# A change to a kernel

A Trainium2 kernel in raw Bass. Each change is traced through the code before it is run; then its result is given, and at the end why.

## The inputs

From the reference program:

~~~python
kernel_name = 'mk_perceiver_d2_seqx_r2_0c2e60'
~~~

The reference program's inputs, by name, type and shape:

~~~text
x: float32 [4, 128, 512]
ctx_1024: float32 [4, 2048, 512]
L0_xattn_Wq: float32 [512, 512]
L0_xattn_bq: float32 [512]
L0_xattn_Wk: float32 [512, 512]
L0_xattn_bk: float32 [512]
L0_xattn_Wv: float32 [512, 512]
L0_xattn_bv: float32 [512]
L0_xattn_Wo: float32 [512, 512]
L0_xattn_bo: float32 [512]
L0_attn_W_in: float32 [2320, 512]
L0_attn_conv_w: float32 [1280, 4]
L0_attn_conv_b: float32 [1280]
L0_attn_dt_bias: float32 [16]
L0_attn_A_log: float32 [16]
L0_attn_D_param: float32 [16]
L0_attn_norm_w: float32 [1024]
L0_attn_W_out: float32 [512, 1024]
L0_ffn_gate_w: float32 [8, 512]
L0_ffn_gate_b: float32 [8]
L0_ffn_expert_bias: float32 [8]
L0_ffn_w1: float32 [8, 512, 2048]
L0_ffn_b1: float32 [8, 2048]
L0_ffn_w2: float32 [8, 2048, 512]
L0_ffn_b2: float32 [8, 512]
L1_xattn_w_q: float32 [512, 512]
L1_xattn_b_q: float32 [512]
L1_xattn_w_kv: float32 [512, 1024]
L1_xattn_b_kv: float32 [1024]
L1_xattn_w_out: float32 [512, 512]
L1_xattn_b_out: float32 [512]
L1_attn_Wq: float32 [512, 512]
L1_attn_bq: float32 [512]
L1_attn_Wk: float32 [512, 512]
L1_attn_bk: float32 [512]
L1_attn_Wv: float32 [512, 512]
L1_attn_bv: float32 [512]
L1_attn_Wo: float32 [512, 512]
L1_attn_bo: float32 [512]
L1_ffn_gate_w: float32 [8, 512]
L1_ffn_w_gate: float32 [8, 256, 512]
L1_ffn_w_up: float32 [8, 256, 512]
L1_ffn_w_down: float32 [8, 512, 256]
~~~

## The kernel

This version passes the check below. Parts that the changes do not touch are left out, as marked.

~~~python
from contextlib import ExitStack
import math
import concourse.bass as bass
from concourse import mybir
F32 = mybir.dt.float32
ALU = mybir.AluOpType
ACT = mybir.ActivationFunctionType
AX = mybir.AxisListType
P = 128
B = 4
T = B * P
D = 512
KD = D // P
Z = 2048
ZB = 512
NZB = Z // ZB
ZC = Z // P
H = 16
DK = D // H
G = H // 4
# ... lines 21 to 25 left out
E = 8
# ... lines 27 to 30 left out
MASK = 1.0e12
# ... lines 32 to 48 left out
class Tiles:
# ... lines 50 to 52 left out
        self.number, self.reader, self.count = {}, {}, {}
# ... lines 54 to 62 left out
    def wait_free(self, pe, key):
        n = self.number[key] - self.banks
        if n >= 0:
            old = self.keys[n]
            pe.wait_ge(self.read[self.reader[old]], self.count[old])
    def wait_ready(self, eng, key):
        eng.wait_ge(self.ready, self.number[key] + 1)
    def wait_read(self, eng, key):
        eng.wait_ge(self.read[self.reader[key]], self.count[key])
    def signal(self, key):
        return self.read[self.reader[key]]
def build(nc, a, out):
    ctx = ExitStack()
    with ctx:
        def sb(name, shape):
            return ctx.enter_context(nc.sbuf_tensor(name, shape, F32))
        def sem(name):
            return ctx.enter_context(nc.semaphore(name))
        F32R = mybir.dt.float32r
        def overlay(name, at, shape, dt=F32):
            size = 4 * math.prod(shape[1:])
            assert at + size <= OVERLAY, name
            return nc.alloc_sbuf_tensor_at(name, shape, dt, offset=overlay_at + at)
        X = sb("X", [P, B, D])
        xn = sb("xn", [P, B, D])
        cols = sb("cols", [P, NCOL])
# ... lines 89 to 97 stand in the diff
        mv = sb("mv", [P, B, 2])
        small = sb("small", [P, 8, B])
        gat = sb("gat", [P, 6, B * E])
        topv = sb("topv", [P, 4, B])
        onehot = sb("onehot", [P, B, E])
        choice = sb("choice", [P, B, E])
        csum_blk = sb("csum_blk", [P, B * NZB, KD])
        csum = sb("csum", [P, KD, B])
# ... lines 106 to 133 stand in the diff
        rows = overlay("rows", 144 * KB, [P, NROW])
# ... lines 135 to 140 stand in the diff
            v = arena[0:dt_p, at * 512:at * 512 + n]
            if len(shape) == 2:
                v = v.rearrange("p (a b) -> p a b", a=shape[0])
# ... lines 144 to 175 left out
        vt = part(44, B, D)
# ... lines 177 to 187 left out
        ps = ctx.enter_context(nc.psum_tensor("ps", [P, 8, 512], F32))
# ... lines 189 to 192 left out
        consts_made = sem("consts_made")
# ... lines 194 to 203 left out
        s3 = [sem("s3_ready"), sem("s3_act"), sem("s3_dve")]
        ctx_loaded = sem("ctx_loaded")
        ctx_split = sem("ctx_split")
# ... lines 207 to 228 stand in the diff
        wo0_loaded = sem("wo0_loaded")
        rows_loaded = sem("rows_loaded")
        wB_loaded = sem("wB_loaded")
# ... lines 232 to 308 left out
        plan3 += [(("gate1", b), "dve") for b in range(B)] + [("choiceT", "act")]
        tiles3 = Tiles(s3, plan3)
# ... lines 311 to 316 stand in the diff
            def wait_in_loop(semaphore, value):
                sp.wait_ge(semaphore, value)
                sp.sem_inc(sp_waited, 1)
            sp.dma_start(X[:], a["x"].rearrange("b p d -> p b d")).then_inc(x_loaded, 16)
# ... lines 321 to 355 stand in the diff
            sp.wait_ge(o_written, B * G + 2)
            sp.dma_start(rows[:], a["rows"]).then_inc(rows_loaded, 16)
            sp.wait_ge(tiles2.ready, tiles2.number[("mo", B - 1)] + 1)
            sp.wait_ge(tiles2.read["dve"], tiles2.count[("mo", B - 1)])
            sp.dma_start(b2, a["b2"]).then_inc(b2_loaded, 16)
# ... lines 361 to 367 left out
            sp.wait_ge(quarter_done, 4 * E + NW)
            sp.wait_ge(y_added, E + 1)
            sp.dma_start(ctx_head, a["ctx_head"]).then_inc(wDE_loaded, 16)
            for dst, src in ((wqA, "wqA"), (wkA, "wkA"), (wvA, "wvA"), (woA, "woA"),
                             (wqB, "wqB"), (wkB, "wkB"), (wvB, "wvB"), (woB, "woB")):
                sp.dma_start(dst, a[src]).then_inc(wDE_loaded, 16)
            sp.wait_ge(tiles3.ready, tiles3.number[("o3", B - 1)] + 1)
            sp.wait_ge(tiles3.ready, tiles3.number[("o4", B - 1)] + 1)
            with sp.Fori(0, E // 2) as i:
                for n in range(2):
                    wait_in_loop(expert_done, i * 2 + n + 1)
                    for dst, src in ((wg[n], "wg"), (wu[n], "wu"), (wd[n], "wd")):
                        sp.dma_start(dst, a[src][bass.ds(i * 2 + n, 1)].rearrange("o p k f -> (o p) k f"))\
                          .then_inc(wF_loaded[n], 16)
            sp.wait_ge(y_added, E + 1 + B)
            sp.dma_start(out.rearrange("b p d -> p b d"), X[:]).then_inc(stored, 16)
# ... lines 384 to 457 stand in the diff
        @block.scalar
        def _(act):
            steps = [0]
            def step(ins):
                steps[0] += 1
                ins.then_inc(act_step, 1)
                act.wait_ge(act_step, steps[0])
# ... lines 465 to 468 left out
            def turn_read(tiles, st, dst):
                for b in range(B):
                    tiles.wait_ready(act, (st, "turn", b))
                    act.activation(dst[:, :, b * P:(b + 1) * P],
                                   ps[:, tiles.bank((st, "turn", b))].rearrange("p (k t) -> p k t", k=KD),
                                   ACT.Copy).then_inc(tiles.read["act"], 1)
# ... lines 475 to 487 stand in the diff
                act.wait_ge(turned, 4 * s + 4)
                for c in range(2):
                    act.activation(probs[:, c * 1024:(c + 1) * 1024],
# ... lines 491 to 523 stand in the diff
            act.wait_ge(pad_zero, 1)
            preb = pre.rearrange("p m (b t) -> p m b t", b=B)
            for m in range(CB):
                tiles2.wait_ready(act, ("xbc", m))
                act.activation(preb[:, m, :, TAPS - 1:], ps[:, tiles2.bank(("xbc", m))].rearrange("p (b t) -> p b t", b=B),
                               ACT.Copy).then_inc(tiles2.read["act"], 1)
# ... lines 530 to 546 left out
            for b in range(B):
                for f in range(2):
                    tiles2.wait_ready(act, ("xt", b, f))
                    act.activation(xtok[:, b, f * 512:(f + 1) * 512], ps[:, tiles2.bank(("xt", b, f))],
                                   ACT.Copy).then_inc(tiles2.read["act"], 1)
# ... lines 552 to 560 left out
            act.sem_inc(sq_ready, 1)
# ... lines 562 to 564 left out
            for b in range(B):
                for f in range(2):
                    tiles2.wait_ready(act, ("gturn", b, f))
                    act.activation(gT[:, 4 * f:4 * f + 4, b * P:(b + 1) * P],
                                   ps[:, tiles2.bank(("gturn", b, f))].rearrange("p (k t) -> p k t", k=4),
                                   ACT.Copy).then_inc(tiles2.read["act"], 1)
# ... lines 571 to 582 left out
            def small_attention(st, norm, kbias, wait_w):
# ... lines 584 to 595 left out
                for b in range(B):
                    for g in range(G):
                        n = b * G + g
                        base = 0 if st == "3" else B * G
# ... lines 600 to 622 left out
            act.activation(choiceT[:], ps[0:E, tiles3.bank("choiceT")], ACT.Copy).then_inc(tiles3.read["act"], 1)
# ... lines 624 to 630 left out
        def _(dve):
            steps = [0]
            def step(ins):
                steps[0] += 1
                ins.then_inc(dve_step, 1)
                dve.wait_ge(dve_step, steps[0])
# ... lines 637 to 644 left out
            def layernorm(n):
# ... lines 646 to 651 left out
                dve.tensor_scalar(small[:, 0], mv[:, :, 1], EPS, None, ALU.add).then_inc(var_ready[n], 1)
                dve.wait_ge(rstd_guess[n], 1)
                newton(small[:, 0], small[:, 1], small[:, 2])
                for b in range(B):
                    dve.tensor_scalar(xn[:, b], X[:, b], mv[:, b, 0:1], small[:, 1, b:b + 1],
                                      ALU.subtract, ALU.mult).then_inc(xn_ready[n], 1)
            def add_output(tiles, st, bias=None):
                if bias is not None:
                    for b in range(B):
                        ins = dve.tensor_tensor(X[:, b], X[:, b], row(bias), ALU.add)
                    step(ins)
                for b in range(B):
                    tiles.wait_ready(dve, (st, b))
# ... lines 665 to 671 stand in the diff
            for m in range(G):
                tiles1.wait_ready(dve, ("q0", m))
                dve.tensor_scalar(xn[:, :, m * P:(m + 1) * P],
# ... lines 675 to 694 stand in the diff
                    ins = dve.tensor_reduce(negmax[:, i % 2, 1 + c:2 + c], ps[:, 2 * c:2 * c + 2], AX.XY, ALU.max)
                ins.then_inc(max_part, 1)
# ... lines 697 to 755 stand in the diff
                tiles2.wait_ready(dve, ("dt", b))
                dve.tensor_tensor(dts[:, 0, b * H:(b + 1) * H], ps[:, tiles2.bank(("dt", b)), 0:H],
                                  row("dt_bias"), ALU.add).then_inc(tiles2.read["dve"], 1)
# ... lines 759 to 762 left out
            dve.tensor_scalar(dts[:, 3], dts[:, 2], 1.0, None, ALU.add).then_inc(dt_in, 1)
# ... lines 764 to 777 left out
            for n, (b, f) in enumerate([(b, f) for b in range(B) for f in range(2)]):
                dve.wait_ge(z_sig, n + 1)
                dve.tensor_tensor(zsil[:, b, f * 512:(f + 1) * 512], ps[:, tiles2.bank(("z", b, f))],
                                  sig[:, n % 4], ALU.mult).then_inc(tiles2.read["dve"], 1)
            preb = pre.rearrange("p m (b t) -> p m b t", b=B)
            def silu(m):
                dve.wait_ge(conv_sig, m + 1)
                dve.tensor_tensor(conv[:, m], conv[:, m], sig[:, m % 4], ALU.mult).then_inc(conv_ready, 1)
            for m in range(CB):
# ... lines 787 to 793 left out
                dve.tensor_scalar(cm, cm, col("conv_b", m), None, ALU.add).then_inc(conv_acc, 1)
# ... lines 795 to 848 left out
            def gating(tiles, st, bias):
                for b in range(B):
                    tiles.wait_ready(dve, (st, b))
                    o = slice(b * E, (b + 1) * E)
                    src = ps[:, tiles.bank((st, b)), 0:E]
# ... lines 854 to 892 left out
            def small_attention(st, norm, qbias, vbias, obias):
# ... lines 894 to 909 left out
                base = 0 if st == "3" else B * G
                for b in range(B):
                    for g in range(G):
                        n = b * G + g
                        tiles3.wait_ready(dve, ("s" + st, b, g))
                        src = ps[:, tiles3.bank(("s" + st, b, g))]
# ... lines 916 to 936 left out
                    src = ps[:, tiles3.bank(("pv" + st, b))]
# ... lines 938 to 965 left out
            dve.sem_inc(choice_ready, 1)
# ... lines 967 to 969 left out
            dve.sem_inc(choice_ready, 1)
            tiles3.wait_read(dve, "choiceT")
            with dve.Fori(0, E // 2) as i:
                for n in range(2):
# ... lines 974 to 980 left out
                    for m in range(IB):
                        dve.wait_ge(g_sig, i * 4 + n * 2 + m + 1)
                        dve.tensor_tensor(huF[n][:, m], ps[:, m], sgF[n][:, m], ALU.mult).then_inc(hu_step, 1)
                        dve.wait_ge(hu_step, i * 4 + n * 2 + m + 1)
                        dve.wait_ge(gu_tile, i * 8 + n * 4 + m * 2 + 2)
                        dve.tensor_tensor(huF[n][:, m], huF[n][:, m], ps[:, 2], ALU.mult).then_inc(hu_ready, 1)
# ... lines 987 to 990 left out
        def _(pe):
            def turn(tiles, st, src, wait):
# ... lines 993 to 1005 left out
            def by_token(tiles, key, xT, b, w, lo, hi, chunks=KD):
                tiles.wait_free(pe, key)
                for k in range(chunks):
# ... lines 1009 to 1019 stand in the diff
            pe.sem_inc(y_added, 1)
# ... lines 1021 to 1027 stand in the diff
            for m in range(G):
                by_channel(tiles1, ("q0", m), wq0, m, xnT0)
            tiles1.wait_read(pe, ("q0", G - 1))
            def three(out, a_hi, a_lo, b_hi, b_lo, first, last):
# ... lines 1032 to 1123 stand in the diff
            for b in range(B):
                by_token(tiles2, ("o0", b), xnT, b, wo0, 0, D)
# ... lines 1126 to 1214 left out
            def small_attention(st, norm, wq, wk, wv, wo, kvT):
# ... lines 1216 to 1237 left out
                base = 0 if st == "3" else B * G
# ... lines 1239 to 1308 left out
def _chunks(w):
    i, o = w.shape
    return w.reshape(i // 128, 128, o).transpose(1, 0, 2)
def kernel(**inputs):
# ... lines 1313 to 1317 left out
    kvw, kvb = v["L1_xattn_w_kv"], v["L1_xattn_b_kv"]
    ctx = v["ctx_1024"]
    w_in = v["L0_attn_W_in"].T
# ... lines 1321 to 1331 stand in the diff
        "w_zdt": _chunks(np.concatenate([w_in[:, :DI], w_in[:, d_dt:]], axis=1)),
        "w_out": _chunks(v["L0_attn_W_out"].T),
        "w1": v["L0_ffn_w1"].reshape(E, KD, P, 4, FQ).transpose(0, 3, 2, 1, 4),
# ... lines 1335 to 1363 left out
~~~

## The check

Each version is built for the chip and then run in the instruction-level simulator with its race detector on. The run must end, and the outputs must be finite and agree with the reference within bounds. A version can fail by a data race, a semaphore race, a deadlock, NaN or inf, wrong values, a read of memory that it has not written, or a refusal by the build. The simulator fills memory that was never written with NaN and refuses most reads of bytes that still belong to an earlier tile.

## Change 1, to the kernel above

~~~diff
--- before.py
+++ after.py
@@ -89,9 +89,6 @@
         bv0 = sb("bv0", [P, D])
         heads_of = sb("heads_of", [P, 4])
         ident = sb("ident", [P, P])
-        upper = sb("upper", [P, P])
-        later = sb("later", [P, P])
-        causal = sb("causal", [P, 4, P])
         ones8 = sb("ones8", [E, P])
         ramp8 = sb("ramp8", [P, E])
         stats = sb("stats", [P, B, 6])
@@ -106,28 +103,26 @@
         negmax = sb("negmax", [P, 2, 4])
         rsum = sb("rsum", [P, 2, 4, 2])
         osum = sb("osum", [P, 3, 4])
-        obuf = sb("obuf", [P, P])
         rinv = sb("rinv", [P, 4, H])
         KB = 1024
-        OVERLAY = 178 * KB
+        OVERLAY = 184 * KB
         overlay_at = -(-nc.sbuf_base // 32) * 32
         sb("fence", [P, (OVERLAY + 32) // 4])
-        ctx_raw = overlay("ctx_raw", 0, [P, KD, ZB])
-        ctx_hi = overlay("ctx_hi", 8 * KB, [P, NZB, KD, ZB], F32R)
-        ctx_lo = overlay("ctx_lo", 40 * KB, [P, NZB, KD, ZB], F32R)
-        KT_hi = [overlay(f"KT_hi{n}", (72 + 16 * n) * KB, [P, Z], F32R) for n in range(2)]
-        KT_lo = [overlay(f"KT_lo{n}", (80 + 16 * n) * KB, [P, Z], F32R) for n in range(2)]
-        V = [overlay(f"V{n}", (104 + 16 * n) * KB, [P, ZC, 2, P], F32R) for n in range(2)]
-        xnT0 = overlay("xnT0", 120 * KB, [P, KD, T])
-        wq0 = overlay("wq0", 128 * KB, [P, KD, D])
-        probs = overlay("probs", 136 * KB, [P, Z])
-        probsT = overlay("probsT", 144 * KB, [P, 2, 2, 4, P], F32R)
-        w_raw = overlay("w_raw", 152 * KB, [P, 2 * KD, P])
-        w_hi = overlay("w_hi", 156 * KB, [P, 2, 2 * KD, P], F32R)
-        w_lo = overlay("w_lo", 164 * KB, [P, 2, 2 * KD, P], F32R)
-        q_heads = overlay("q_heads", 172 * KB, [P, 4, P])
-        q_hi = overlay("q_hi", 174 * KB, [P, 4, P], F32R)
-        q_lo = overlay("q_lo", 176 * KB, [P, 4, P], F32R)
+        ctx_raw = overlay("ctx_raw", 0, [P, KD // 2, ZB])
+        ctx_hi = overlay("ctx_hi", 4 * KB, [P, NZB, KD, ZB], F32R)
+        ctx_lo = overlay("ctx_lo", 36 * KB, [P, NZB, KD, ZB], F32R)
+        KT_hi = [overlay(f"KT_hi{n}", (68 + 16 * n) * KB, [P, Z], F32R) for n in range(2)]
+        KT_lo = [overlay(f"KT_lo{n}", (76 + 16 * n) * KB, [P, Z], F32R) for n in range(2)]
+        w_raw = overlay("w_raw", 84 * KB, [P, 2, KD, D])
+        V = [overlay(f"V{n}", (100 + 16 * n) * KB, [P, ZC, 2 * P]) for n in range(2)]
+        xnT0 = overlay("xnT0", 116 * KB, [P, KD, T])
+        wq0 = overlay("wq0", 124 * KB, [P, KD, D])
+        probs = overlay("probs", 132 * KB, [P, Z])
+        probsT = overlay("probsT", 140 * KB, [P, 4, 4, P])
+        w_hi = overlay("w_hi", 148 * KB, [P, 2, KD, D], F32R)
+        w_lo = overlay("w_lo", 164 * KB, [P, 2, KD, D], F32R)
+        q_hi = overlay("q_hi", 180 * KB, [P, 4, P], F32R)
+        q_lo = overlay("q_lo", 182 * KB, [P, 4, P], F32R)
         ARENA = 136 * 256
         arena = overlay("arena", 0, [P, ARENA])
         xnT = overlay("xnT", 136 * KB, [P, KD, T])
@@ -135,6 +130,9 @@
         choiceT = overlay("choiceT", 165 * KB, [E, T])
         choiceE = overlay("choiceE", 167 * KB, [E, 2, T])
         dts = overlay("dts", 171 * KB, [P, 10, B * H])
+        causal = overlay("causal", 174 * KB, [P, 4, P])
+        upper = overlay("upper", 176 * KB, [P, P])
+        later = overlay("later", 177 * KB, [P, P])
         def part(at, *shape, dt_p=P):
             n = math.prod(shape)
             assert at * 512 + n <= ARENA, (at, shape)
@@ -207,22 +205,22 @@
         ctx_summed = sem("ctx_summed")
         w_loaded = sem("w_loaded")
         w_split = sem("w_split")
+        masks_made = sem("masks_made")
         pool_step = sem("pool_step")
         q_ready = sem("q_ready")
-        q_masked = sem("q_masked")
         q_hi_made = sem("q_hi_made")
+        q_rest_made = sem("q_rest_made")
         w_hi_made = sem("w_hi_made")
         ctx_hi_made = sem("ctx_hi_made")
         kv_tile = sem("kv_tile")
         kv_hi = sem("kv_hi")
-        kv_lo = sem("kv_lo")
+        kv_read = sem("kv_read")
         scores_ready = sem("scores_ready")
         max_part = sem("max_part")
         max_ready = sem("max_ready")
         probs_ready = sem("probs_ready")
         turned = sem("turned")
-        probsT_hi = sem("probsT_hi")
-        probsT_lo = sem("probsT_lo")
+        probsT_read = {"act": sem("probsT_act"), "dve": sem("probsT_dve")}
         pv_done = sem("pv_done")
         norm_step = sem("norm_step")
         o_written = sem("o_written")
@@ -311,6 +309,13 @@
         SM = 0.5
         QSCALE = 1.0 / math.sqrt(DK)
         NORMS = ["n0", "n1", "n2", "n3", "n4", "n5"]
+        def value_tiles(i):
+            i = i % H
+            return ([i], 1) if i < 8 else ([], 0) if i < 12 else ([2 * i - 24, 2 * i - 23], 0)
+        PROLOGUE = NZB + ZC // 2
+        def tiles_before(i):
+            return sum(1 + len(value_tiles(n)[0]) for n in range(i))
+        assert tiles_before(H) == 2 * H
         block = ctx.enter_context(nc.Block())
         @block.sync
         def _(sp):
@@ -321,35 +326,20 @@
             sp.dma_start(cols[:], a["cols"]).then_inc(consts_loaded, 16)
             sp.dma_start(bv0[:], a["bv0"]).then_inc(consts_loaded, 16)
             sp.dma_start(wq0[:], a["wq0"]).then_inc(w0_loaded, 16)
-            def load_weights(n, group):
-                if n is not None:
-                    wait_in_loop(w_split, n)
-                sp.dma_start(w_raw[:], a["w_kv0"][group]).then_inc(w_loaded, 16)
-            def load_context(m, batch, j):
-                if m is not None:
+            sp.dma_start(w_raw[:], a["w_kv0"]).then_inc(w_loaded, 16)
+            for m in range(2 * NZB):
+                if m >= 1:
+                    sp.wait_ge(ctx_split, m)
+                    sp.wait_ge(ctx_summed, m)
+                sp.dma_start(ctx_raw[:], a["ctxT"][0, m // 2, m % 2]).then_inc(ctx_loaded, 16)
+            with sp.Fori(0, B - 1) as b:
+                for n in range(2 * NZB):
+                    m = b * 2 * NZB + (2 * NZB + n)
                     wait_in_loop(ctx_split, m)
                     wait_in_loop(ctx_summed, m)
-                sp.dma_start(ctx_raw[:], a["ctxT"][batch, j]).then_inc(ctx_loaded, 16)
-            load_weights(None, 0)
-            load_context(None, 0, 0)
-            load_weights(1, 1)
-            for j in range(1, NZB):
-                load_context(j, 0, j)
-            def loads(b, last):
-                for g in range(G):
-                    if not last or g < 2:
-                        load_weights(b * G + (g + 2), (g + 2) % G)
-                    if g >= 1 and not last:
-                        for j in ([0] if g == 1 else [1, 2, 3] if g == 2 else []):
-                            m = b * NZB + (NZB + j)
-                            wait_in_loop(ctx_split, m)
-                            wait_in_loop(ctx_summed, m)
-                            sp.dma_start(ctx_raw[:], a["ctxT"][bass.ds(b + 1, 1), j].rearrange("o p k z -> (o p) k z"))\
-                              .then_inc(ctx_loaded, 16)
-            with sp.Fori(0, B - 1) as b:
-                loads(b, False)
-            loads(B - 1, True)
-            sp.wait_ge(kv_tile, 2 * NZB * G * B)
+                    sp.dma_start(ctx_raw[:], a["ctxT"][bass.ds(b + 1, 1), n // 2, n % 2]
+                                 .rearrange("o p k z -> (o p) k z")).then_inc(ctx_loaded, 16)
+            sp.wait_ge(kv_tile, PROLOGUE + 2 * H * B - 12)
             sp.dma_start(wo0, a["wo0"]).then_inc(wo0_loaded, 16)
             for dst, src in ((w_xbc, "w_xbc"), (w_zdt, "w_zdt"), (w_out, "w_out")):
                 sp.dma_start(dst, a[src]).then_inc(wB_loaded, 16)
@@ -384,74 +374,74 @@
             sp.wait_ge(stored, 16)
         @block.gpsimd
         def _(pool):
-            pool.memset(ident[:], 0.0).then_inc(consts_made, 1)
-            pool.memset(upper[:], 1.0).then_inc(consts_made, 1)
-            pool.memset(later[:], 1.0).then_inc(consts_made, 1)
-            pool.memset(causal[:], 0.0).then_inc(consts_made, 1)
+            def near_diagonal(m, start, keep, fill, pattern, channel, made, count):
+                pool.memset(m, start).then_inc(made, 1)
+                pool.wait_ge(made, count)
+                pool.affine_select(out=m, in_=m, compare_op=keep, fill=fill, base=0, pattern=pattern,
+                                   channel_multiplier=channel).then_inc(made, 1)
+            near_diagonal(ident[:], 0.0, ALU.not_equal, 1.0, [[-1, P]], 1, consts_made, 1)
+            pool.iota(ramp8[:], [[-1, E]], base=E, channel_multiplier=0, allow_small_or_imprecise_dtypes=True)\
+                .then_inc(consts_made, 1)
             pool.memset(ones8[:], 1.0).then_inc(consts_made, 1)
             pool.memset(heads_of[:], 0.0).then_inc(consts_made, 1)
-            pool.iota(ramp8[:], [[-1, E]], base=E, channel_multiplier=0, allow_small_or_imprecise_dtypes=True)\
-                .then_inc(consts_made, 1)
-            pool.wait_ge(consts_made, 7)
             for r in range(4):
+                pool.wait_ge(consts_made, 5 + r)
                 pool.memset(heads_of[r * DK:(r + 1) * DK, r:r + 1], 1.0).then_inc(consts_made, 1)
-                pool.wait_ge(consts_made, 8 + r)
-            pool.affine_select(out=ident[:], in_=ident[:], compare_op=ALU.not_equal, fill=1.0,
-                               base=0, pattern=[[-1, P]], channel_multiplier=1).then_inc(consts_made, 1)
-            pool.affine_select(out=upper[:], in_=upper[:], compare_op=ALU.is_ge, fill=0.0,
-                               base=0, pattern=[[1, P]], channel_multiplier=-1).then_inc(consts_made, 1)
-            pool.affine_select(out=later[:], in_=later[:], compare_op=ALU.is_gt, fill=0.0,
-                               base=0, pattern=[[-1, P]], channel_multiplier=1).then_inc(consts_made, 1)
-            pool.affine_select(out=causal[:], in_=causal[:], compare_op=ALU.is_gt, fill=-MASK,
-                               base=0, pattern=[[0, 4], [-1, P]], channel_multiplier=1)\
-                .then_inc(consts_made, 1)
-            def split(hi, lo, raw, steps, sem_out, sem_step):
+            pool.wait_ge(consts_made, 9)
+            def split_context(m, n):
+                j, k = n // 2, slice(n % 2 * 2, n % 2 * 2 + 2)
+                pool.wait_ge(ctx_loaded, (m + 1) * 16)
                 pool.sem_inc(pool_step, 1)
-                pool.tensor_copy(hi, raw).then_inc(sem_step, 1)
-                pool.wait_ge(sem_step, steps)
-                pool.tensor_tensor(lo, raw, hi.bitcast(F32), ALU.subtract).then_inc(sem_out, 1)
-            def split_weights(n, slot):
-                pool.wait_ge(w_loaded, (n + 1) * 16)
-                split(w_hi[:, slot], w_lo[:, slot], w_raw[:], n + 1, w_split, w_hi_made)
-            def split_context(m, j):
-                pool.wait_ge(ctx_loaded, (m + 1) * 16)
-                split(ctx_hi[:, j], ctx_lo[:, j], ctx_raw[:], m + 1, ctx_split, ctx_hi_made)
-            def split_queries(n, src):
-                pool.tensor_tensor(q_heads[:], src, heads_of[:].unsqueeze(2).to_broadcast([P, 4, P]), ALU.mult)\
-                    .then_inc(q_masked, 1)
-                pool.wait_ge(q_masked, n + 1)
-                split(q_hi[:], q_lo[:], q_heads[:], n + 1, q_ready, q_hi_made)
+                pool.tensor_copy(ctx_hi[:, j, k], ctx_raw[:]).then_inc(ctx_hi_made, 1)
+                pool.wait_ge(ctx_hi_made, m + 1)
+                pool.tensor_tensor(ctx_lo[:, j, k], ctx_raw[:], ctx_hi[:, j, k].bitcast(F32), ALU.subtract)\
+                    .then_inc(ctx_split, 1)
+            def split_queries(n, q):
+                mask = heads_of[:].unsqueeze(2).to_broadcast([P, 4, P])
+                pool.sem_inc(pool_step, 1)
+                pool.tensor_tensor(q_hi[:], q, mask, ALU.mult).then_inc(q_hi_made, 1)
+                pool.wait_ge(q_hi_made, n + 1)
+                pool.sem_inc(pool_step, 1)
+                pool.tensor_tensor(q_lo[:], q, q_hi[:].bitcast(F32), ALU.subtract).then_inc(q_rest_made, 1)
+                pool.wait_ge(q_rest_made, n + 1)
+                pool.tensor_tensor(q_lo[:], q_lo[:].bitcast(F32), mask, ALU.mult).then_inc(q_ready, 1)
             def queries(batch, g):
                 v = xn[:, batch, g * P:(g + 1) * P] if isinstance(batch, int) else \
                     xn[:, bass.ds(batch, 1), g * P:(g + 1) * P].rearrange("p o t -> p (o t)")
                 return v.unsqueeze(1).to_broadcast([P, 4, P])
-            pool.wait_ge(consts_made, 15)
-            split_weights(0, 0)
             split_context(0, 0)
-            split_weights(1, 1)
+            split_context(1, 1)
+            pool.wait_ge(w_loaded, 16)
+            for n in range(2):
+                pool.tensor_copy(w_hi[:, n], w_raw[:, n]).then_inc(w_hi_made, 1)
+                pool.wait_ge(w_hi_made, n + 1)
+                pool.tensor_tensor(w_lo[:, n], w_raw[:, n], w_hi[:, n].bitcast(F32), ALU.subtract)\
+                    .then_inc(w_split, 1)
+            for n in range(2, 2 * NZB):
+                split_context(n, n)
             tiles1.wait_read(pool, ("q0", G - 1))
             split_queries(0, queries(0, 0))
-            for j in range(1, NZB):
-                split_context(j, j)
             def batch_splits(b, last):
                 for g in range(G):
-                    n = b * G + g
-                    if not last or g < 2:
-                        pool.wait_ge(kv_tile, n * 8 + 8)
-                        split_weights(n + 2, g % 2)
                     if g == 2 and not last:
-                        for j in range(3):
-                            pool.wait_ge(kv_tile, b * 32 + 2 * (12 + j + 1))
-                            split_context(b * NZB + (NZB + j), j)
-                    if not last or g < G - 1:
-                        pool.wait_ge(scores_ready, n * 8 + 8)
-                        split_queries(n + 1, queries(b + 1 if g == G - 1 else b, (g + 1) % G))
-                    if g == 2 and not last:
-                        pool.wait_ge(kv_tile, b * 32 + 32)
-                        split_context(b * NZB + (NZB + 3), 3)
+                        for n in range(2 * NZB):
+                            if n % 2 == 0:
+                                pool.wait_ge(kv_tile, b * 2 * H + (PROLOGUE + tiles_before(8 + n // 2) + 1))
+                            split_context(b * 2 * NZB + (2 * NZB + n), n)
+                            if n == 5:
+                                next_queries(b, g)
+                    elif not last or g < G - 1:
+                        next_queries(b, g)
+            def next_queries(b, g):
+                pool.wait_ge(scores_ready, b * 2 * H + (8 * g + 8))
+                split_queries(b * G + (g + 1), queries(b + 1 if g == G - 1 else b, (g + 1) % G))
             with pool.Fori(0, B - 1) as b:
                 batch_splits(b, False)
             batch_splits(B - 1, True)
+            pool.wait_ge(o_written, B * G + 2)
+            near_diagonal(upper[:], 1.0, ALU.is_ge, 0.0, [[1, P]], -1, masks_made, 1)
+            near_diagonal(later[:], 1.0, ALU.is_gt, 0.0, [[-1, P]], 1, masks_made, 3)
+            near_diagonal(causal[:], 0.0, ALU.is_gt, -MASK, [[0, 4], [-1, P]], 1, masks_made, 5)
             pool.wait_ge(tiles2.ready, tiles2.number[("o0", B - 1)] + 1)
             pool.memset(pre.rearrange("p m (b t) -> p m b t", b=B)[:, :, :, 0:TAPS - 1], 0.0)\
                 .then_inc(pad_zero, 1)
@@ -475,13 +465,9 @@
             rstd_start(0)
             turn_read(tiles1, "n0", xnT0)
             act.wait_ge(consts_loaded, 32)
-            def k_rounded(t, g, j):
-                act.wait_ge(kv_tile, 2 * t + 1)
+            def k_rounded(tile, g, j):
+                act.wait_ge(kv_tile, tile + 1)
                 act.activation(KT_hi[g % 2][:, j * ZB:(j + 1) * ZB], ps[:, 7], ACT.Identity, bias=col("bk0", g))\
-                   .then_inc(kv_hi, 1)
-            def v_rounded(t, g, j):
-                act.wait_ge(kv_tile, 2 * t + 2)
-                act.activation(V[g % 2][:, 4 * j:4 * j + 4, 0], ps[:, 7].rearrange("p (c d) -> p c d", c=4), ACT.Copy)\
                    .then_inc(kv_hi, 1)
             def exps(s, i):
                 act.wait_ge(max_ready, s + 1)
@@ -491,33 +477,27 @@
                                    ps[:, 2 * c:2 * c + 2].rearrange("p a z -> p (a z)"), ACT.Exp,
                                    bias=negmax[:, i % 2, 0:1], accum_out=rsum[:, (i // 4) % 2, i % 4, c:c + 1])\
                        .then_inc(probs_ready, 1)
-            def probs_rounded(s, quarters):
-                for q in quarters:
-                    act.wait_ge(turned, 4 * s + (q + 1 + 4))
-                    act.wait_ge(pv_done, 4 * s + (q + 1))
-                    act.activation(probsT[:, q % 2, 0], ps[:, 4 + q % 2].rearrange("p (c q) -> p c q", c=4), ACT.Copy)\
-                       .then_inc(probsT_hi, 1)
-            def head(s, i, before=True, scores=True, project=True):
-                g, j = (i // 4 + 1) % G, i % 4
+            def probs_read(s, q):
+                act.wait_ge(turned, 4 * s + (q + 1 + 4))
+                act.activation(probsT[:, q], ps[:, 4].rearrange("p (c q) -> p c q", c=4), ACT.Copy)\
+                   .then_inc(probsT_read["act"], 1)
+            def head(s, i, tile, before=True, scores=True, project=True):
                 if before:
-                    probs_rounded(s - 1, (0, 1))
+                    probs_read(s - 1, 0)
                 if project:
-                    k_rounded(s + 4, g, j)
+                    k_rounded(tile, (i // 4 + 1) % G, i % 4)
                 if before:
-                    probs_rounded(s - 1, (2, 3))
+                    probs_read(s - 1, 2)
                 if scores:
                     exps(s, i)
-                if project:
-                    v_rounded(s + 4, g, j)
             for j in range(NZB):
-                k_rounded(j, 0, j)
-                v_rounded(j, 0, j)
-            head(0, 0, before=False)
+                k_rounded(3 * j, 0, j)
+            head(0, 0, PROLOGUE, before=False)
             with act.Fori(0, B - 1) as b:
                 for i in range(1, H + 1):
-                    head(b * H + i, i)
+                    head(b * H + i, i, b * 2 * H + (PROLOGUE + tiles_before(i)))
             for i in range(1, H + 1):
-                head((B - 1) * H + i, i, scores=i < H, project=i < H - G)
+                head((B - 1) * H + i, i, (B - 1) * 2 * H + PROLOGUE + tiles_before(i), scores=i < H, project=i < H - G)
             turn_read(tiles2, "a0", xnT)
             rstd_start(1)
             turn_read(tiles2, "n1", xnT)
@@ -665,7 +645,7 @@
                     ins = dve.tensor_tensor(X[:, b], ps[:, tiles.bank((st, b))], X[:, b], ALU.add)
                     ins.then_inc(tiles.read["dve"], 1)
                 tiles.wait_read(dve, (st, B - 1))
-            dve.wait_ge(consts_made, 15)
+            dve.wait_ge(consts_made, 9)
             dve.wait_ge(x_loaded, 16)
             layernorm(0)
             dve.wait_ge(consts_loaded, 32)
@@ -675,20 +655,23 @@
                                   ps[:, tiles1.bank(("q0", m))].rearrange("p (b t) -> p b t", b=B), col("bq0", m), QSCALE,
                                   ALU.add, ALU.mult).then_inc(tiles1.read["dve"], 1)
             tiles1.wait_read(dve, ("q0", G - 1))
-            def k_rest(t, g, j):
-                dve.wait_ge(kv_hi, 2 * t + 1)
+            def k_rest(k, g, j):
+                dve.wait_ge(kv_hi, k + 1)
                 o = slice(j * ZB, (j + 1) * ZB)
                 dve.scalar_tensor_tensor(KT_lo[g % 2][:, o], ps[:, 7], col("bk0", g), KT_hi[g % 2][:, o].bitcast(F32),
-                                         ALU.add, ALU.subtract).then_inc(kv_lo, 1)
-            def v_rest(t, g, j):
-                dve.wait_ge(kv_hi, 2 * t + 2)
-                dve.tensor_tensor(V[g % 2][:, 4 * j:4 * j + 4, 1], ps[:, 7].rearrange("p (c d) -> p c d", c=4),
-                                  V[g % 2][:, 4 * j:4 * j + 4, 0].bitcast(F32), ALU.subtract).then_inc(kv_lo, 1)
-            def context_sum(m):
+                                         ALU.add, ALU.subtract).then_inc(kv_read, 1)
+            def v_read(tile, v, pair):
+                dve.wait_ge(kv_tile, tile + 1)
+                dve.tensor_tensor(V[pair][:, 2 * v:2 * v + 2], ps[:, 7].rearrange("p (c d) -> p c d", c=2),
+                                  bv0[:, pair * 2 * P:(pair + 1) * 2 * P].unsqueeze(1).to_broadcast([P, 2, 2 * P]),
+                                  ALU.add).then_inc(kv_read, 1)
+            def context_sum(m, n):
                 dve.wait_ge(ctx_loaded, m * 16 + 16)
-                dst = csum_blk[:, m] if isinstance(m, int) else \
-                    csum_blk[:, bass.ds(m, 1)].rearrange("p o k -> p (o k)")
+                o = slice(n % 2 * 2, n % 2 * 2 + 2)
+                dst = csum_blk[:, m // 2, o] if isinstance(m, int) else \
+                    csum_blk[:, bass.ds(now_b[0] * NZB + (NZB + n // 2), 1), o].rearrange("p o k -> p (o k)")
                 dve.tensor_reduce(dst, ctx_raw[:], AX.X, ALU.add).then_inc(ctx_summed, 1)
+            now_b = [None]
             def maxima(s, i):
                 for c in range(2):
                     dve.wait_ge(scores_ready, 2 * s + c + 1)
@@ -697,59 +680,56 @@
                 dve.wait_ge(max_part, s + 1)
                 dve.tensor_scalar(negmax[:, i % 2, 0:1], negmax[:, i % 2, 1:2], negmax[:, i % 2, 2:3], -1.0,
                                   ALU.max, ALU.mult).then_inc(max_ready, 1)
-            def probs_rest(s, quarters):
-                for q in quarters:
-                    dve.wait_ge(probsT_hi, 4 * s + (q + 1))
-                    dve.tensor_tensor(probsT[:, q % 2, 1], ps[:, 4 + q % 2].rearrange("p (c q) -> p c q", c=4),
-                                      probsT[:, q % 2, 0].bitcast(F32), ALU.subtract).then_inc(probsT_lo, 1)
-            def group_output(n, i, batch):
-                g = (i // 4) % G
-                O = ps[:, 6, (g % 2) * 256:(g % 2 + 1) * 256].rearrange("p (h a d) -> p h a d", h=4, a=2)
-                o4 = obuf[:].rearrange("p (h d) -> p h d", h=4)
-                steps_n = [0]
-                def own(ins):
-                    steps_n[0] += 1
+            def probs_read(s, q):
+                dve.wait_ge(turned, 4 * s + (q + 1 + 4))
+                dve.tensor_copy(probsT[:, q], ps[:, 5].rearrange("p (c q) -> p c q", c=4))\
+                   .then_inc(probsT_read["dve"], 1)
+            def group_output(n, g, batch):
+                def own(ins, k):
                     ins.then_inc(norm_step, 1)
-                    dve.wait_ge(norm_step, n * 6 + steps_n[0])
-                dve.wait_ge(pv_done, n * 16 + 16 + 2)
-                own(dve.tensor_tensor(osum[:, 0], rsum[:, g % 2, :, 0], rsum[:, g % 2, :, 1], ALU.add))
-                own(dve.tensor_scalar(osum[:, 1], osum[:, 0], 1e-10, None, ALU.add))
-                own(dve.reciprocal(osum[:, 2], osum[:, 1]))
-                own(dve.tensor_tensor(o4, bv0[:, g * P:(g + 1) * P].rearrange("p (h d) -> p h d", h=4),
-                                      osum[:, 0].unsqueeze(2).to_broadcast([P, 4, DK]), ALU.mult))
-                own(dve.tensor_tensor(o4, O[:, :, 0], o4, ALU.add))
-                own(dve.tensor_tensor(o4, O[:, :, 1], o4, ALU.add))
+                    dve.wait_ge(norm_step, n * 3 + k)
+                dve.wait_ge(pv_done, n * 4 + 4)
+                own(dve.tensor_tensor(osum[:, 0], rsum[:, g % 2, :, 0], rsum[:, g % 2, :, 1], ALU.add), 1)
+                own(dve.tensor_scalar(osum[:, 1], osum[:, 0], 1e-10, None, ALU.add), 2)
+                own(dve.reciprocal(osum[:, 2], osum[:, 1]), 3)
                 dst = xn[:, batch, g * P:(g + 1) * P] if isinstance(batch, int) else \
                     xn[:, bass.ds(batch, 1), g * P:(g + 1) * P].rearrange("p o t -> p (o t)")
-                dve.tensor_tensor(dst.rearrange("p (h d) -> p h d", h=4), o4,
+                dve.tensor_tensor(dst.rearrange("p (h d) -> p h d", h=4),
+                                  ps[:, 6, g % 2 * P:(g % 2 + 1) * P].rearrange("p (h d) -> p h d", h=4),
                                   osum[:, 2].unsqueeze(2).to_broadcast([P, 4, DK]), ALU.mult).then_inc(o_written, 1)
-            def head(s, i, b=None, before=True, scores=True, project=True, more_context=True):
-                g, j = (i // 4 + 1) % G, i % 4
+            def head(s, i, tile, b=None, before=True, scores=True, project=True, values=True, more_context=True):
                 if scores:
                     maxima(s, i)
                 if before:
-                    probs_rest(s - 1, (0, 1))
+                    probs_read(s - 1, 1)
                 if project:
-                    k_rest(s + 4, g, j)
+                    k_rest(s + NZB, (i // 4 + 1) % G, i % 4)
                 if before:
-                    probs_rest(s - 1, (2, 3))
+                    probs_read(s - 1, 3)
                 if more_context and 9 <= i <= 12:
-                    context_sum(b * NZB + (NZB + i - 9))
-                if project:
-                    v_rest(s + 4, g, j)
+                    for n in range(2 * (i - 9), 2 * (i - 9) + 2):
+                        context_sum(b * 2 * NZB + (2 * NZB + n), n)
+                if values:
+                    for k, v in enumerate(value_tiles(i)[0]):
+                        v_read(tile + (1 + k), v, value_tiles(i)[1])
                 if before and i % 4 == 0:
-                    group_output(b * G + (i // 4 - 1), i - 1, b)
+                    group_output(b * G + (i // 4 - 1), i // 4 - 1, b)
             for j in range(NZB):
-                context_sum(j)
+                context_sum(2 * j, 0)
+                context_sum(2 * j + 1, 1)
                 k_rest(j, 0, j)
-                v_rest(j, 0, j)
-            head(0, 0, before=False)
+                v_read(3 * j + 1, 2 * j, 0)
+                v_read(3 * j + 2, 2 * j + 1, 0)
+            head(0, 0, PROLOGUE, before=False, more_context=False)
             with dve.Fori(0, B - 1) as b:
+                now_b[0] = b
                 for i in range(1, H + 1):
-                    head(b * H + i, i, b)
+                    head(b * H + i, i, b * 2 * H + (PROLOGUE + tiles_before(i)), b)
             for i in range(1, H + 1):
-                head((B - 1) * H + i, i, B - 1, scores=i < H, project=i < H - G, more_context=False)
+                head((B - 1) * H + i, i, (B - 1) * 2 * H + PROLOGUE + tiles_before(i), B - 1, scores=i < H,
+                     project=i < H - G, values=i < 8, more_context=False)
             dve.wait_ge(rows_loaded, 16)
+            dve.wait_ge(masks_made, 6)
             add_output(tiles2, "o0", "bo0")
             layernorm(1)
             for b in range(B):
@@ -1009,11 +989,11 @@
                     ins = pe.matmul(ps[:, tiles.bank(key), 0:hi - lo], xT[:, k, b * P:(b + 1) * P], w[:, k, lo:hi],
                                     start=(k == 0), stop=(k == chunks - 1))
                 ins.then_inc(tiles.ready, 1)
-            pe.sem_inc(kv_lo, 1)
+            pe.sem_inc(kv_read, 1)
             pe.sem_inc(probs_ready, 2)
             pe.sem_inc(turned, 4)
-            pe.sem_inc(probsT_lo, 2)
-            pe.sem_inc(pv_done, 2)
+            pe.sem_inc(probsT_read["act"], 1)
+            pe.sem_inc(probsT_read["dve"], 1)
             pe.sem_inc(o_written, 2)
             pe.sem_inc(quarter_done, NW)
             pe.sem_inc(h_written, 2)
@@ -1021,7 +1001,7 @@
             pe.sem_inc(expert_done, 2)
             pe.sem_inc(spread, 2)
             pe.sem_inc(hu_ready, 4)
-            pe.wait_ge(consts_made, 15)
+            pe.wait_ge(consts_made, 9)
             turn(tiles1, "n0", xn, lambda b: pe.wait_ge(xn_ready[0], b + 1))
             tiles1.wait_read(pe, ("n0", "turn", B - 1))
             pe.wait_ge(w0_loaded, 16)
@@ -1032,92 +1012,91 @@
                 pe.matmul(out, a_hi, b_hi, start=first, stop=False)
                 pe.matmul(out, a_hi, b_lo, start=False, stop=False)
                 return pe.matmul(out, a_lo, b_hi, start=False, stop=last)
-            def project_k(t, g, j):
-                pe.wait_ge(kv_lo, 2 * t + 1)
-                if j == 0:
-                    pe.wait_ge(w_split, group_of(t) + 1)
-                if g == 0:
-                    pe.wait_ge(ctx_split, block_of(t, j))
+            def project_k(tile, g, j):
+                pe.wait_ge(kv_read, tile + 1)
+                o = slice(g * P, (g + 1) * P)
                 for k in range(KD):
-                    ins = three(ps[:, 7], w_hi[:, g % 2, k], w_lo[:, g % 2, k], ctx_hi[:, j, k], ctx_lo[:, j, k],
+                    ins = three(ps[:, 7], w_hi[:, 0, k, o], w_lo[:, 0, k, o], ctx_hi[:, j, k], ctx_lo[:, j, k],
                                 k == 0, k == KD - 1)
                 ins.then_inc(kv_tile, 1)
-            def project_v(t, g, j):
-                pe.wait_ge(kv_lo, 2 * t + 2)
-                for c in range(4):
+            def project_v(tile, v, pair):
+                pe.wait_ge(kv_read, tile + 1)
+                w = slice(pair * 2 * P, (pair + 1) * 2 * P)
+                for c in range(2):
+                    j, o = v // 2, slice((2 * (v % 2) + c) * P, (2 * (v % 2) + c + 1) * P)
                     for k in range(KD):
-                        o = slice(c * P, (c + 1) * P)
-                        ins = three(ps[:, 7, o], ctx_hi[:, j, k, o], ctx_lo[:, j, k, o],
-                                    w_hi[:, g % 2, KD + k], w_lo[:, g % 2, KD + k], k == 0, k == KD - 1)
+                        ins = three(ps[:, 7, c * 2 * P:(c + 1) * 2 * P], ctx_hi[:, j, k, o], ctx_lo[:, j, k, o],
+                                    w_hi[:, 1, k, w], w_lo[:, 1, k, w], k == 0, k == KD - 1)
                 ins.then_inc(kv_tile, 1)
-            def scores_of(s, i):
+            def scores_of(s, i, n, tile):
                 g, r = (i // 4) % G, i % 4
                 if r == 0:
-                    pe.wait_ge(q_ready, group_of(s) + 1)
-                    pe.wait_ge(kv_lo, 2 * s + 8 + 1)
+                    pe.wait_ge(q_ready, n + 1)
+                    pe.wait_ge(kv_read, tile + 1)
                 for c in range(2):
                     pe.wait_ge(probs_ready, 2 * s + c + 1)
                     for z in range(2 * c, 2 * c + 2):
                         o = slice(z * ZB, (z + 1) * ZB)
                         ins = three(ps[:, z], q_hi[:, r], q_lo[:, r], KT_hi[g % 2][:, o], KT_lo[g % 2][:, o], True, True)
                     ins.then_inc(scores_ready, 1)
+            READER = ("act", "dve")
             def turn_probs(s, q):
                 pe.wait_ge(probs_ready, 2 * s + (q // 2 + 3))
-                pe.wait_ge(probsT_lo, 4 * s + (q + 1))
+                pe.wait_ge(probsT_read[READER[q % 2]], 2 * s + (q // 2 + 1))
                 for c in range(4 * q, 4 * q + 4):
                     ins = pe.transpose(ps[:, 4 + q % 2, (c % 4) * P:(c % 4 + 1) * P],
                                        probs[:, c * P:(c + 1) * P], ident[:])
                 ins.then_inc(turned, 1)
-            def values(s, i, q):
+            def values(s, i, n, q):
                 g, r = (i // 4) % G, i % 4
-                pe.wait_ge(probsT_lo, 4 * s + (q + 3))
+                pe.wait_ge(probsT_read[READER[q % 2]], 2 * s + (q // 2 + 2))
                 if q == 0 and r == 0:
-                    pe.wait_ge(o_written, group_of(s) + 1)
-                at = (g % 2) * 256 + r * 2 * DK
-                both = ps[:, 6, at:at + 2 * DK].rearrange("p (a d) -> p a d", a=2)
+                    pe.wait_ge(o_written, n + 1)
+                at, d = g % 2 * P + r * DK, g % 2 * P + r * DK
                 for c in range(4 * q, 4 * q + 4):
-                    pe.matmul(both, probsT[:, q % 2, 0, c % 4], V[g % 2][:, c, :, r * DK:(r + 1) * DK],
-                              start=(c == 0), stop=False)
-                    ins = pe.matmul(both[:, 0], probsT[:, q % 2, 1, c % 4], V[g % 2][:, c, 0, r * DK:(r + 1) * DK],
-                                    start=False, stop=(c == ZC - 1))
-                ins.then_inc(pv_done, 1)
-            now = [None, 0]
-            def group_of(s):
-                return s // 4 if isinstance(s, int) else now[0] * G + now[1] // 4
-            def block_of(t, j):
-                return (t // 16) * NZB + j + 1 if isinstance(t, int) else (now[0] + 1) * NZB + j + 1
-            def head(s, i, before=True, scores=True, project=True):
-                g, j = (i // 4 + 1) % G, i % 4
+                    ins = pe.matmul(ps[:, 6, at:at + DK], probsT[:, q, c % 4], V[g // 2][:, c, d:d + DK],
+                                    start=(c == 0), stop=(c == ZC - 1))
+                if q == 3:
+                    ins.then_inc(pv_done, 1)
+            def head(s, i, n, tile, before=True, scores=True, project=True, more_values=True):
+                vt, pair = value_tiles(i)
+                vt = vt if more_values else []
                 if scores:
-                    now[1] = i
-                    scores_of(s, i)
+                    scores_of(s, i, n + i // 4, tile)
                 if before:
                     turn_probs(s - 1, 0)
                     turn_probs(s - 1, 1)
                 if project:
-                    now[1] = i + 4
-                    project_k(s + 4, g, j)
+                    if i % H >= 12:
+                        pe.wait_ge(ctx_split, n * 2 + (2 * NZB + 2 * (i % H - 12) + 2))
+                    project_k(tile, (i // 4 + 1) % G, i % 4)
                 if before:
-                    now[1] = i - 1
-                    values(s - 1, i - 1, 0)
+                    m = n + (i - 1) // 4
+                    values(s - 1, i - 1, m, 0)
                     turn_probs(s - 1, 2)
-                    values(s - 1, i - 1, 1)
+                    values(s - 1, i - 1, m, 1)
                     turn_probs(s - 1, 3)
-                if project:
-                    project_v(s + 4, g, j)
+                if vt:
+                    project_v(tile + 1, vt[0], pair)
                 if before:
-                    values(s - 1, i - 1, 2)
-                    values(s - 1, i - 1, 3)
+                    values(s - 1, i - 1, m, 2)
+                if len(vt) > 1:
+                    project_v(tile + 2, vt[1], pair)
+                if before:
+                    values(s - 1, i - 1, m, 3)
             for j in range(NZB):
-                project_k(j, 0, j)
-                project_v(j, 0, j)
-            head(0, 0, before=False)
+                pe.wait_ge(ctx_split, 2 * j + 2)
+                pe.wait_ge(w_split, 2)
+                project_k(3 * j, 0, j)
+                project_v(3 * j + 1, 2 * j, 0)
+                project_v(3 * j + 2, 2 * j + 1, 0)
+            head(0, 0, 0, PROLOGUE, before=False)
             with pe.Fori(0, B - 1) as b:
-                now[0] = b
                 for i in range(1, H + 1):
-                    head(b * H + i, i)
+                    head(b * H + i, i, b * G, b * 2 * H + (PROLOGUE + tiles_before(i)))
             for i in range(1, H + 1):
-                head((B - 1) * H + i, i, scores=i < H, project=i < H - G)
+                head((B - 1) * H + i, i, (B - 1) * G, (B - 1) * 2 * H + PROLOGUE + tiles_before(i), scores=i < H,
+                     project=i < H - G, more_values=i < 8)
             turn(tiles2, "a0", xn, lambda b: pe.wait_ge(o_written, B * G + 2))
             tiles2.wait_read(pe, ("a0", "turn", B - 1))
             pe.wait_ge(wo0_loaded, 16)
@@ -1321,11 +1300,10 @@
     d_xbc, d_dt = DI, DI + CB * P
     arrays = {
         "x": v["x"],
-        "ctxT": ctx.reshape(B, NZB, ZB, KD, P).transpose(0, 1, 4, 3, 2),
+        "ctxT": ctx.reshape(B, NZB, ZB, 2, KD // 2, P).transpose(0, 1, 3, 5, 4, 2),
         "ctx_head": ctx[:, :P].reshape(B, P, KD, P).transpose(3, 2, 0, 1).reshape(P, KD, T),
         "wq0": _chunks(v["L0_xattn_Wq"].T),
-        "w_kv0": np.stack([_chunks(v[n].T).reshape(P, KD, G, P) for n in ("L0_xattn_Wk", "L0_xattn_Wv")])
-            .transpose(3, 1, 0, 2, 4).reshape(G, P, 2 * KD, P),
+        "w_kv0": np.stack([_chunks(v[n].T) for n in ("L0_xattn_Wk", "L0_xattn_Wv")], axis=1),
         "bv0": np.broadcast_to(v["L0_xattn_bv"], (P, D)),
         "wo0": _chunks(v["L0_xattn_Wo"].T),
         "w_xbc": _chunks(w_in[:, d_xbc:d_dt]),
~~~

### Trace

1. The hunks, in order.
   - SBUF: `upper`, `later`, `causal` and `obuf` leave their own space. The overlay grows from 178 to 184 KiB and is re-laid. The three masks go to 174–177.5 KiB.
   - Semaphores: `masks_made`, `q_rest_made`, `kv_read` and `probsT_read` are added. `q_masked`, `kv_lo` and `probsT_hi/lo` are removed.
   - Helpers: `value_tiles`, `PROLOGUE`, `tiles_before`.
   - sync: one weight load, context in half blocks.
   - gpsimd: constants, splits, queries, late masks.
   - scalar: K rounding, even quarters of probs.
   - vector: K rest, V with bias, odd quarters, `group_output`.
   - tensor: projections, fp32 values, waits.
   - Host: `ctxT` and `w_kv0` layouts.

2. Layout in KiB: ctx_raw 0–4, ctx_hi 4–36, ctx_lo 36–68, KT0 68–84, KT1 84–100, V0 100–116, V1 116–132, probs 132–140, probsT 140–148, w_hi 148–164, w_lo 164–180, q_hi 180–182, q_lo 182–184. The sum ends exactly at `OVERLAY`. Outside it 3.5 KiB go and the overlay gains 6, so growth is 2.5 KiB. `NCOL` is unseen, so the total cannot be formed.

3. Aliases. `w_raw` (84–100) lies on KT1. KT1's first write is ACT's head 0, after a tile from a PE that passed `pe.wait_ge(w_split, 2)`, so Pool has finished reading. `xnT0` and `wq0` lie under V1, first written after head 0's V tile; PE issues that after the q0 matmuls, and the Trainium skill's TensorE page says matmuls complete in program order.

4. Tile counts. Heads 0–7 make 2 tiles, 8–11 one, 12–15 three: 16+4+12 = 32, as asserted. The prologue makes 4 K and 8 V, giving 12 = `PROLOGUE`. Over four batches 12+128 less the last batch's 12 V and K tiles of heads 12–15 is 128, which equals `PROLOGUE + 2 * H * B - 12`. `kv_read` is seeded 1, so tile t waits for t earlier reads.

5. Does the wo0/w_xbc load strike live KT0? It follows the last projection, while KT and V are still read. Context space now ends at 68 KiB instead of 72. The `part` offsets of those weights are left out, so this is not decided.

6. Context refill. Block j's last reader is K of group 3 at head 8+j. Pool waits `tiles_before(8 + n // 2) + 1`, exactly that tile. PE at head 12, b=0 waits ctx_split 8+0+2 = 10, at head 15 it waits 16. For b=2 head 15 it waits 32. These match eight halves per batch.

7. Can the refill deadlock? DVE head 9 wants loads 8 and 9; load 9 needs split 8, which needs head 8's K tile, already issued. Head 12 wants halves 6 and 7; load 7 needs split 6, which follows `next_queries` (scores through head 11) and head 11's K tile. All of these precede what DVE blocks. The prologue also moves: DVE sums halves 0 and 1 before `k_rest`, Pool splits both and then the weights, and PE waits for 2 and 2. No cycle appears.

8. V slots. V0 for the next batch is written in heads 12–15 and was last read in PE's head 8. V1 chunks 0–1 are rewritten at head 16, where `values(s-1, 15, ...)` still reads V1. Quarter 0 (chunks 0–3) is issued before `project_v(tile + 1, ...)`, whose completion DVE awaits, so the order holds. Chunk 2v+c agrees with j=v//2 and the column slice; `V[g // 2]` and `g % 2 * P + r * DK` pick the right head.

9. Probabilities. With seeds of 1, `turn_probs(s,0)` waits act 2s+1 and q=2 waits 2s+2; `values` adds one more. Slot q is overwritten after the turn for s, which PE issues after all values of s-1. ACT's `exps` still waits `turned` 4s+4 before replacing probs. The removed `pv_done` wait is therefore covered.

10. Queries. `q_lo` is q−q_hi, which equals q outside the mask, then `q_lo[:].bitcast(F32), mask` zeroes it, behind `q_rest_made`. Rewriting waits for scores b·32+8g+8, and PE waits `q_ready` n+1. The Pool ops touch only SBUF.

11. Output group. V holds the bias, so O/(sum+eps) equals the old expression. `pv_done` rises once per head, matching n·4+4. Norm steps run three per group. DVE reads one PSUM operand.

12. Is bank 6 safe? `group_output` reads half g%2 of `ps[:, 6]` while PE may write the other half for the next group. Formerly PE's first `values` waited on `probsT_lo`, incremented by DVE after its PSUM reads. Now quarter 0 waits only `probsT_read["act"]` and `o_written` n+1, which with the seed of 2 proves only the group two back. Take s=4: PE head 5 waits kv_read (reads before `group_output` in DVE's head 4) and dve count 9 (head 4's quarter 3, also earlier). No printed wait orders group 0's read before group 1's quarter 0. The bytes differ, but the skill's PSUM page says different addresses in one bank × quadrant still collide.

13. How close are they? After the `pv_done` increment PE issues twelve 512-column score matmuls, two turns and a K projection, and it needs ACT's read of quarter 0. DVE runs three tiny ops and a 128-column read, after at most a pending V read. The accesses are far apart in time though unordered by semaphore; they would fault only under a bank-grain ordering test.

14. Masks. Pool waits `o_written` 18 before writing on w_lo; PE's last projection is long past. Each wait needs all the counts up to its own value, and DVE waits 6 before the layernorm that feeds PE. `dts` ends at 173.5. Constants reach 2+1+1+1+4 = 9.

15. Host. `ctxT` becomes [B, NZB, 2, P, 2, 512] and `w_kv0` [P, 2, 4, 512], both matching their tiles.

16. Weighing. Counts, slots and layouts agree. The riskiest access is the unordered bank 6 read of step 12, on disjoint bytes and separated by long PE work; same-half reuse is closed by `pe.wait_ge(o_written, n + 1)`. The weight offsets of step 5 stay unseen. The forecast is a pass, with a bank conflict as the main alternative.

Verdict before the run: it passes the check (chance of passing: 66 in 100).

### Result

The version failed with a data race.

~~~text
PsumBankConflict: PSUM bank conflict (core 0): PE WRITE(ps) and the earlier DVE READ(ps) both use PSUM bank 6, partitions 0-31, and nothing orders them: the earlier instruction is DVE instruction #78 and engine PE is only synchronized with DVE instructions through #74.
Prior Instruction I-2079 : DVE TensorTensor out=[dt.float32@xn_set:R[DVE_tmp_2084][[2048, 128], [1, 128]]] in=[dt.float32@ps_set+3072:[[4096, 128], [1, 128]], dt.float32@osum_set+8:[[12, 128], [1, 4], [0, 32]]] op=AluOpType.mult  update:S[o_written]++1
Current Instruction I-4862 :  PE Matmult wait:S[o_written]>=R[PE_tmp_4693] out=[dt.float32@ps_set+3200:[[4096, 128], [1, 32]]] in=[dt.float32@V0_57_set+128:[[4096, 128], [1, 32]], dt.float32@probsT_62_set:[[2048, 128], [1, 128]]] start_tensor_calc=True stop_tensor_calc=False tile_size=(128, 128) tile_position=(0, 0) 
~~~

## Trying a fix

Step 12 found it: DVE #78 is group 0's final multiply at `ps_set+3072`, PE's write at `ps_set+3200` is group 1's first quarter, both in bank 6. PE knows DVE only through #74. The wait must include the immediately preceding group's `o_written` increment.

~~~diff
--- before.py
+++ after.py
@@ -1052,5 +1052,5 @@
                 pe.wait_ge(probsT_read[READER[q % 2]], 2 * s + (q // 2 + 2))
                 if q == 0 and r == 0:
-                    pe.wait_ge(o_written, n + 1)
+                    pe.wait_ge(o_written, n + 2)
                 at, d = g % 2 * P + r * DK, g % 2 * P + r * DK
                 for c in range(4 * q, 4 * q + 4):
~~~

With seed 2, `n + 2` requires the outputs of groups 0 to n-1, so every bank 6 read precedes the next group's writes. Deadlock is the new risk. The output needs `pv_done` and V tiles from the preceding PE head; at head 12 the context sums need splits enabled by head 11's K tile and scores. None needs the waiting matmul. A later fault in left-out code, such as arena placement, remains possible. Chance of passing: 87 in 100.

The patched version passed the check.

The pass confirms that ordering group n after group n-1's output closes the race, and that the version builds and runs in the simulator without deadlock; the patched version was not run on a chip. `n + 2` cures the fault by a real dependency and adds no more order than bank 6 needs. It gives up the overlap of `group_output`'s last steps with the next group's first `values`. The rest of the change stays.

## Why change 1 failed

The rule: TensorE and VectorE accesses to one PSUM bank and quadrant need an order, even at different addresses. The check enforces it, and the Trainium skill's PSUM page states it.

Before the change `pe.wait_ge(probsT_lo, 4 * s + (q + 3))` protected this place, since `probs_rest` runs on DVE after `group_output`. Change 1 gave quarter 0 to ACT.

On a chip, the page measures a collision error and wrong data when such accesses overlap. Whether these overlap depends on timing, not run.

The trace in hindsight. Step 12 found the exact pair: "No printed wait orders group 0's read before group 1's quarter 0." Its counts hold on recounting: 23 for `kv_read`, 9 for the DVE `probsT_read`, and 2 for `o_written`, met by the seed. It cited the right rule.

Step 13 went wrong: "The accesses are far apart in time though unordered by semaphore". It let estimated durations stand in for an order and made the fault depend on "a bank-grain ordering test". The check's race detector asks for an order, and the PSUM page gives the rule by bank × quadrant, so step 12 already decided the case.

Step 16 repeated the error and called same-half reuse closed by `pe.wait_ge(o_written, n + 1)`. That is true for bytes, but it is not enough for the bank.

Step 5 left the early `wo0` and `w_xbc` load undecided. The patched version keeps it, and the check reported no race there, but the offsets of those weights are not printed, so the text cannot show why.

To carry over. When a PSUM read moves from one engine to another, list which later PE writes into any shared bank relied on that reader's semaphore, and recount the remaining wait with its seed. Between two engines, treat two column halves of one bank in the same quadrant as one resource, and do not accept distance in time as an order.
